# A change to a kernel

A Trainium2 kernel in raw Bass for eight cores. Each change is traced through the code before it is run; then its result is given, and at the end why.

## The inputs

From the reference program:

~~~python
kernel_name = 'mk_xattn_ffn_d2_seqx_r8_2bdd24'
~~~

The reference program's inputs, by name, type and shape, before any split over the cores:

~~~text
x: float32 [4, 256, 256]
ctx_1024: float32 [4, 256, 128]
mask_BxS2_bf1: bool [4, 256]
L0_xattn_Wq: float32 [256, 2048]
L0_xattn_Wk: float32 [128, 1024]
L0_xattn_Wv: float32 [128, 1024]
L0_xattn_Wo: float32 [2048, 256]
L0_ffn_gate_w: float32 [8, 256]
L0_ffn_w_gate: float32 [8, 256, 176]
L0_ffn_w_up: float32 [8, 256, 176]
L0_ffn_w_down: float32 [8, 176, 256]
L0_ffn_shgate_w: float32 [256]
L0_ffn_shw_gate: float32 [256, 352]
L0_ffn_shw_up: float32 [256, 352]
L0_ffn_shw_down: float32 [352, 256]
L1_xattn_in_proj_w: float32 [256, 128]
L1_xattn_conv_w: float32 [256, 1, 4]
L1_xattn_conv_b: float32 [256]
L1_xattn_x_proj_w: float32 [40, 256]
L1_xattn_dt_proj_w: float32 [256, 8]
L1_xattn_dt_proj_b: float32 [256]
L1_xattn_A_log: float32 [256, 16]
L1_xattn_D: float32 [256]
L1_ffn_gate_w: float32 [256, 768]
L1_ffn_up_w: float32 [256, 768]
L1_ffn_down_w: float32 [768, 256]
L1_ffn_gate_scale: float32 [768]
L1_ffn_up_scale: float32 [768]
L1_ffn_down_scale: float32 [256]
~~~

## The kernel

This version passes the check below. Parts that the changes do not touch are left out, as marked.

~~~python
import math
from contextlib import ExitStack
import concourse.bass as bass
from concourse import mybir
F32 = mybir.dt.float32
BF16 = mybir.dt.bfloat16
U8 = mybir.dt.uint8
I32 = mybir.dt.int32
ALU = mybir.AluOpType
ACT = mybir.ActivationFunctionType
AX = mybir.AxisListType
P = 128
CORES = 8
B, T, D = 4, 256, 256
C = 128
HEADS, G = 16, 8
DB = D // P
ST = T // P
TB = T // P
OWN, OTHER = 0, 1
E, HE, HS = 8, 176, 352
CH = 2 * HE
CHUNKS = (E * HE + HS) // CH
CB = -(-CH // P)
CH_LAST = CH - (CB - 1) * P
DOWN_AT = 2 * DB * CH
# ... lines 27 to 29 left out
PART1 = DB * HID1
ROUND = 768
ROUNDS = 3 * PART1 // ROUND
NS, RANK, TAPS = 16, 8, 4
XP = RANK + 2 * NS
ET = 2
PAIRS = NS // 2
BC = 4
BC_TURNS = 2
EPS = 1e-5
MASKED = 1e30
LOG1P = [0.9999999705406568, -0.49999501516786626, 0.3331927134249427, -0.2484436989243044, 0.19111431080478863,
         -0.13674769705383674, 0.07836166801762622, -0.02958850739253811, 0.005253457797007794]
SMALL = [
    ("ident", P), ("in_w", ET * P), ("conv_w", ET * TAPS), ("conv_b", ET), ("xp_w", ET * XP), ("dt_w", ET * P), ("dt_b", ET),
    ("a_log", ET * NS), ("d_skip", ET), ("past_flag", 1), ("xp_scale", 1),
    ("g_scale", J1), ("u_scale", J1), ("route_w", DB * 10), ("lower", E * E),
]
EARLY = 4
SMALL_AT = {}
SMALL_COLS = 0
# ... lines 51 to 53 left out
PAIR_IN_ROUND = (None, None, 0, 1, 2, 3, 4, 5)
FILLS = 8
FILL_BANK = (5, 6, 7, 5, 6, 7, 5, 6)
SHARED = CHUNKS - 1
CHUNK_ORDER = (SHARED, 0, 1, 2, 3)
ITEMS = [(OTHER, k) for k in CHUNK_ORDER] + [(OWN, k) for k in CHUNK_ORDER]
ITEMS_OF = [[m for m, (tb, _) in enumerate(ITEMS) if tb == block] for block in (OWN, OTHER)]
ROUND_ORDER = (4, 5, 0, 1, 2, 3)
ROUND_STEPS = [(n, step) for n in ROUND_ORDER for step in range(4)]
ROUND_AT_ITEM = (0, 3, 3, 1, 3, 4, 3, 3, 4, 0)
assert sum(ROUND_AT_ITEM) == len(ROUND_STEPS)
ROUNDER = 1.5 * 2.0 ** 20
WARM = (4, 4, 1)
WARM_START = 5
ROWS_AT_ITEM = (3, 5)
MARKS_AT_ITEM = (4, 6)
RESIDUAL_AT_ITEM = 7
def build_program(nc, x, ctx_t, ctx_seq, wkv, wq, wo, ffn0, ffn1, small, mask, down_scale, bc_rows, out):
    stack = ExitStack()
    with stack:
        def sb(name, shape, dt=F32):
            return stack.enter_context(nc.sbuf_tensor(name, shape, dt))
        def sem(name):
            return stack.enter_context(nc.semaphore(name))
        sm = sb("sm", [P, SMALL_COLS])
        xs = sb("xs", [P, TB, D])
        ctx = sb("ctx", [P, T])
        seq = sb("seq", [P, T])
# ... lines 82 to 84 left out
        wkv_sb = w0[CHUNK_ORDER[-1]][:, 0:2 * G * P]
        raw1 = [sb(f"raw1_{n}", [P, PART1])[:, :] for n in ("gate", "up", "down")]
        mask_row = sb("mask_row", [1, T], U8)
        mask_f = sb("mask_f", [1, T])
# ... lines 89 to 93 left out
        PR = 2
# ... lines 95 to 103 left out
        xn = sb("xn", [P, TB, D])
        bn = sb("bn", [P, TB, 6])
        mv = sb("mv", [P, TB, 2])
        rstd = sb("rstd", [P, TB])
        shift = sb("shift", [P, TB])
        neg_half = sb("neg_half", [P, TB])
        xc_th = sb("xc_th", [P, 2, ET, T])
        xc, th = xc_th[:, 0, :, :], xc_th[:, 1, :, :]
        expo = xc_th[:, :, :, :].rearrange("p a e l -> p (a e l)")[:, 0:ROUND]
        uu = sb("uu", [P, ET, T])
        dtt = sb("dtt", [P, ET, T])
# ... lines 115 to 117 left out
        ypair = sb("ypair", [P, 2, ET, P])
        ys = sb("ys", [P, ET, P])
        yz = sb("yz", [P, ET, P])
        xp_rows = sb("xp_rows", [XP, T])
        b_rows = sb("b_rows", [P, BC_TURNS * BC, T])
        c_rows = sb("c_rows", [P, BC_TURNS * BC, P])
        acoef = sb("acoef", [P, ET, NS])
        dhalf = sb("dhalf", [P, ET])
        lg = sb("lg", [P, 10])
        ex = sb("ex", [P, TB, 10])
        gt, eq = sb("gt", [P, E, E]), sb("eq", [P, E, E])
        rk = sb("rk", [P, E])
        r1 = sb("r1", [P, 1])
        cm = sb("cm", [P, TB, 10])
        gcoef = sb("gcoef", [P, J1])
        bases = sb("bases", [P, E + 1])
        lx = sb("lx", [P, E])
        largest = sb("largest", [P, 2, ROUNDS])
        nan_flag = sb("nan_flag", [P, 1])
        HID, HT = 4, 2
        hid = prob[:, :, :, :, :].rearrange("p a h t n -> p (a h t n)")[:, 0:HID * CB * P].rearrange("p (k n) -> p k n", k=HID)
        kt_flat = kt[:, :, :].rearrange("p g t -> p (g t)")
        nan_part = [kt_flat[:, i * ROUND:(i + 1) * ROUND] for i in range(2)]
        hidt = pt[:, :, :, :, :].rearrange("p a s h t -> p (a s h t)")[:, 0:HT * CB * P].rearrange("p (k b t) -> p k b t", k=HT, b=CB)
        qt_flat = qt[:, :, :, :].rearrange("p a h t -> p (a h t)")
        x_left = qt_flat[:, 0:D].rearrange("p (d t) -> p d t", d=DB)
        x_parts = [qt_flat[:, D + i * P:D + (i + 1) * P].bitcast(BF16).rearrange("p (d t) -> p d t", d=DB) for i in range(3)]
        ring_flat = ring[:, :, :, :, :].rearrange("p a n e l -> p (a n e l)")
        hid1 = ring_flat[:, 0:HID1].rearrange("p (j n) -> p j n", j=J1)
        round16 = [raw1[k].bitcast(BF16) for k in range(2)]
        bank = [stack.enter_context(nc.psum_tensor(f"bank{i}", [P, 512], F32)) for i in range(8)]
        sums = [bank[1], bank[0]]
        misc = bank[1]
        tile1 = lambda n, j, count=1: bank[2 + 2 * (j // 2) + n][:, j % 2 * P:(j % 2 + count) * P]
        kt_fill = lambda i: kt[:, 2 * i:2 * i + 2, :].rearrange("p g t -> p (g t)")
        vv_fill = lambda i: vv[:, (i - 4) // 2, (i - 4) % 2 * 512:((i - 4) % 2 + 1) * 512]
        def small_(name):
            a, b = SMALL_AT[name]
            return sm[:, a:b]
        ident, in_w, xp_w, dt_w = (small_(n) for n in ("ident", "in_w", "xp_w", "dt_w"))
        conv_w, conv_b, dt_b, d_skip = (small_(n) for n in ("conv_w", "conv_b", "dt_b", "d_skip"))
        past_flag, route_w = small_("past_flag"), small_("route_w")
        early_in, small_in, seq_in, ctx_in, x_in, wv_in, mask_in, dsc_in, wo_in = (
            sem(n) for n in ("early_in", "small_in", "seq_in", "ctx_in", "x_in", "wv_in", "mask_in", "dsc_in", "wo_in"))
        wk_in = [sem(f"wk_in{i}") for i in range(2)]
        wq_in = [sem(f"wq_in{i}") for i in range(3)]
        w0_in = [sem(f"w0_in{k}") for k in range(CHUNKS)]
        ffn1_in = [sem(f"ffn1_in{i}") for i in range(3)]
        rows_out, out_done = sem("rows_out"), sem("out_done")
        bc_in = [sem(f"bc_in{i}") for i in range(NS // BC)]
        a_chain, v_chain, g_chain = sem("a_chain"), sem("v_chain"), sem("g_chain")
        mv_ready, rstd_ready, xn_ready, z_shift, xt_filled, xt_ready = (
            sem(n) for n in ("mv_ready", "rstd_ready", "xn_ready", "z_shift", "xt_filled", "xt_ready"))
        in_filled, conv_done, pre_tanh, pre_u, xp_filled, xp_ready, dt_filled, dt_read, pre_e, dt_ready, a_exp, coef_ready = (
            sem(n) for n in ("in_filled", "conv_done", "pre_tanh", "pre_u", "xp_filled", "xp_ready", "dt_filled",
                             "dt_read", "pre_e", "dt_ready", "a_exp", "coef_ready"))
        da_zero, da_ready, dbu_ready, scanned, times_c, y_init, y_added, y_done, yz_ready, yt_filled = (
            sem(n) for n in ("da_zero", "da_ready", "dbu_ready", "scanned", "times_c", "y_init", "y_added", "y_done", "yz_ready", "yt_filled"))
        fill_done, fill_copied, mbias_ready, many_ready, ones_ready, mask_cast, mask_spread = (
            sem(n) for n in ("fill_done", "fill_copied", "mbias_ready", "many_ready", "ones_ready", "mask_cast", "mask_spread"))
        q_filled, q_ready = sem("q_filled"), sem("q_ready")
        s_filled, s_masked, p_exp, p_norm, t_filled, pt_ready, v_filled, ot_ready = (
            sem(n) for n in ("s_filled", "s_masked", "p_exp", "p_norm", "t_filled", "pt_ready", "v_filled", "ot_ready"))
        o_summed = [sem("o_summed_own"), sem("o_summed_other")]
        xs_kept = sem("xs_kept")
        lg_filled, lg_copied, lg_ready, lg_exp, shared_exp, pad_zero = (
            sem(n) for n in ("lg_filled", "lg_copied", "lg_ready", "lg_exp", "shared_exp", "pad_zero"))
# ... lines 185 to 189 left out
        g1_filled, u1_filled, h1_silu, h1_ready, d1_done, out_ready = (
            sem(n) for n in ("g1_filled", "u1_filled", "h1_silu", "h1_ready", "d1_done", "out_ready"))
        LN_ATT, LN_MOE_OTHER, LN_MOE_OWN, LN_Z_OTHER, LN_Z_OWN, LN_FP8 = range(6)
        XN_ATT, XN_OTHER, XN_OWN, XN_FP8 = range(4)
        XT_ATT, XT_OTHER, XT_OWN, XT_FP8 = range(4)
        side = lambda tb: 1 if tb == OTHER else 2
        BOTH = (OWN, OTHER)
        block = stack.enter_context(nc.Block())
        @block.sync
        def _(sp):
            sp.dma_start(xs[:, :, :], x).then_inc(x_in, 16)
            sp.dma_start(ctx[:, :], ctx_t).then_inc(ctx_in, 16)
            sp.dma_start(wkv_sb[:, 0:2 * P], wkv[:, 0:2 * P]).then_inc(wk_in[0], 16)
# ... lines 203 to 207 left out
            def bc_load(k):
                n, turn = slice(k * BC, (k + 1) * BC), slice(k % BC_TURNS * BC, (k % BC_TURNS + 1) * BC)
                if k >= BC_TURNS:
                    sp.wait_ge(times_c, (k - BC_TURNS + 1) * BC // 2)
                sp.dma_start(b_rows[:, turn, :], bc_rows[n, :].unsqueeze(0).to_broadcast([P, BC, T])).then_inc(bc_in[k], 16)
                sp.dma_start(c_rows[:, turn, :], own_c[n, :].unsqueeze(0).to_broadcast([P, BC, P])).then_inc(bc_in[k], 16)
            def w0_load(k):
                sp.dma_start(w0[k][:, :], ffn0[k]).then_inc(w0_in[k], 16)
# ... lines 216 to 234 left out
            sp.wait_ge(out_ready, 1)
            sp.dma_start(out, xs[:, OWN, :]).then_inc(out_done, 16)
            sp.wait_ge(out_done, 16)
        @block.tensor
        def _(pe):
            mm, transpose = nc.tensor.matmul, nc.tensor.transpose
            def ln_transpose(n, target, blocks):
                pe.wait_ge(xn_ready, n + 1)
                for d in range(DB):
                    for i, tb in enumerate(blocks):
                        at = (d * len(blocks) + i) * P
                        last = transpose(target[:, at:at + P], xn[:, tb, d * P:(d + 1) * P], ident)
                last.then_inc(xt_filled, 1)
            def fill(i):
# ... lines 249 to 254 left out
                if i < 4:
                    pe.wait_ge(wk_in[i > 0], 16)
                    for g in (2 * i, 2 * i + 1):
                        last = mm(b[:, g % 2 * T:(g % 2 + 1) * T], wkv_sb[:, g * P:(g + 1) * P], ctx[:, :], start=True, stop=True)
                else:
                    t, half = divmod(i - 4, 2)
                    pe.wait_ge(wv_in, 16)
                    last = mm(b[:, :], ctx[:, t * P:(t + 1) * P], wkv_sb[:, G * P + half * 512:G * P + (half + 1) * 512],
                              start=True, stop=True)
                last.then_inc(fill_done, 1)
            def keep_clock(n):
                for _ in range(n):
                    mm(bank[2][:, 0:P], ident, ident, start=True, stop=True)
            def dt_rows():
                pe.wait_ge(pre_u, ET)
                pe.wait_ge(small_in, 16)
                for e in range(ET):
                    last = mm(misc[0:XP, 0:T], xp_w[:, e * XP:(e + 1) * XP], uu[:, e, :], start=e == 0, stop=e == ET - 1)
                last.then_inc(xp_filled, 1)
            def dt_steps():
                pe.wait_ge(xp_ready, 1)
                for e in range(ET):
                    last = mm(misc[:, e * T:(e + 1) * T], dt_w[0:RANK, e * P:(e + 1) * P], xp_rows[0:RANK, :], start=True, stop=True)
                last.then_inc(dt_filled, 1)
            def queries(g):
                half, at = divmod(g, G // 2)
                pe.wait_ge(wq_in[2 if half else g > 0], 16)
                if g == 0:
                    pe.wait_ge(xt_ready, XT_ATT + 1)
                else:
                    pe.wait_ge(q_ready, g)
                for h in range(2):
                    w = slice((2 * at + h) * P, (2 * at + h + 1) * P)
                    for d in range(DB):
                        last = mm(bank[2][:, h * T:(h + 1) * T], wq_sb[:, half, d, w], xnt[:, d, :], start=d == 0, stop=d == DB - 1)
                last.then_inc(q_filled, 1)
            def scores(g):
                pe.wait_ge(q_ready, g + 1)
                for h in range(2):
                    if g:
                        pe.wait_ge(s_masked, 2 * (g - 1) + h + 1)
                    if g % 2 == 0 and h == 0:
                        pe.wait_ge(fill_copied, g // 2 + 1)
                    for tb in range(TB):
                        last = mm(bank[3 + h][:, tb * T:(tb + 1) * T], qt[:, g % 2, h, tb * P:(tb + 1) * P], kt[:, g, :], start=True, stop=True)
                    last.then_inc(s_filled, 1)
            def prob_transposes(g):
                for h in range(2):
                    if g == 0:
                        pe.wait_ge(fill_copied, FILLS - 1 + h)
                    else:
                        pe.wait_ge(pt_ready, 2 * (g - 1) + h + 1)
                    pe.wait_ge(p_norm, 2 * g + h + 1)
                    for s in range(ST):
                        for tb in range(TB):
                            at = (s * TB + tb) * P
                            last = transpose(bank[5 + h][:, at:at + P], prob[:, g % PR, h, tb, s * P:(s + 1) * P], ident)
                    last.then_inc(t_filled, 1)
            def values(g):
                pe.wait_ge(pt_ready, 2 * (g + 1))
                if g:
                    pe.wait_ge(ot_ready, g)
                else:
                    pe.wait_ge(fill_copied, FILLS)
                for s in range(ST):
                    last = mm(bank[7][:, :], vv[:, s, g * P:(g + 1) * P], pt[:, g % 2, s, :, :].rearrange("p h t -> p (h t)"),
                              start=s == 0, stop=s == ST - 1)
                last.then_inc(v_filled, 1)
            def outputs(g, tb):
                pe.wait_ge(ot_ready, g + 1)
                if g == 0:
                    pe.wait_ge(wo_in, 16)
                    pe.wait_ge(dt_read, ET)
                for h in range(2):
                    last = mm(sums[tb][:, 0:D], ot[:, g, h, tb * P:(tb + 1) * P], wo_sb[:, 2 * g + h, :],
                              start=g == 0 and h == 0, stop=g == G - 1 and h == 1)
                last.then_inc(o_summed[tb], 1)
            pe.wait_ge(zeros_ready, 1)
            for _ in range(WARM_START):
                mm(bank[2][:, 0:D], yz[:, 0, :], yz[:, :, :].rearrange("p e l -> p (e l)"), start=True, stop=True)
            pe.wait_ge(early_in, 16)
            pe.wait_ge(seq_in, 16)
            for e in range(ET):
                last = mm(misc[:, e * T:(e + 1) * T], in_w[:, e * P:(e + 1) * P], seq[:, :], start=True, stop=True)
            last.then_inc(in_filled, 1)
            ln_transpose(XN_ATT, bank[0], BOTH)
            pe.wait_ge(ones_ready, 1)
            pe.wait_ge(mask_cast, 1)
            mm(bank[7][:, 0:T], ones_row[:, :], mask_f[:, :], start=True, stop=True).then_inc(mask_spread, 1)
            pe.wait_ge(ctx_in, 16)
            fill(0)
            queries(0)
            for r in range(G):
# ... lines 348 to 367 left out
                if r >= 2:
                    outputs(r - 2, OTHER)
            prob_transposes(G - 1)
            values(G - 2)
            outputs(2, OWN)
            values(G - 1)
            outputs(G - 2, OTHER)
            outputs(G - 1, OTHER)
            for g in range(3, G - 1):
                outputs(g, OWN)
            def tokens_of(tb):
                ln_transpose(XN_OTHER if tb == OTHER else XN_OWN, bank[6], (tb,))
            def logits_of(tb):
                pe.wait_ge(xt_ready, 1 + side(tb))
                for d in range(DB):
                    last = mm(sums[tb][:, 0:10], xnt[:, d, tb * P:(tb + 1) * P], route_w[:, d * 10:(d + 1) * 10], start=d == 0, stop=d == DB - 1)
                last.then_inc(lg_filled, 1)
            def gate_up(m):
                tb, k = ITEMS[m]
                pe.wait_ge(w0_in[k], 16)
                if m >= 2:
                    pe.wait_ge(h_ready, m - 1)
                for n, filled in enumerate((g_filled, u_filled)):
                    for d in range(DB):
                        at = (n * DB + d) * CH
                        last = mm(bank[2 + 2 * n + m % 2][:, 0:CH], xnt[:, d, tb * P:(tb + 1) * P], w0[k][:, at:at + CH],
                                  start=d == 0, stop=d == DB - 1)
                    last.then_inc(filled, 1)
            def hid_transposes(m):
                pe.wait_ge(h_ready, m + 1)
                if m >= 2:
                    pe.wait_ge(ht_ready, m - 1)
                if m == 0:
                    pe.wait_ge(pad_zero, 1)
                for n in range(CB):
                    last = transpose(bank[6 + m % 2][:, n * P:(n + 1) * P], hid[:, m % HID, n * P:(n + 1) * P], ident)
                last.then_inc(ht_filled, 1)
            def down(m):
                tb, k = ITEMS[m]
                pe.wait_ge(ht_ready, m + 1)
                if m == ITEMS_OF[tb][0]:
                    pe.wait_ge(lg_copied, side(tb))
                for n in range(CB):
                    rows = P if n < CB - 1 else CH_LAST
                    last = mm(sums[tb][:, 0:D], hidt[0:rows, m % HT, n, :], w0[k][0:rows, DOWN_AT + n * D:DOWN_AT + (n + 1) * D],
                              start=m == ITEMS_OF[tb][0] and n == 0, stop=m == ITEMS_OF[tb][-1] and n == CB - 1)
                last.then_inc(d_done, 1)
            tokens_of(OTHER)
            outputs(G - 1, OWN)
            logits_of(OTHER)
            M = len(ITEMS)
            for m in range(M):
                gate_up(m)
                if m == 2:
                    pe.wait_ge(ht_ready, 1)
                    tokens_of(OWN)
                if m == 3:
                    logits_of(OWN)
                if m == M - 1:
                    mm(sums[OWN][:, 0:D], ident, xs[:, OWN, :], start=False, stop=False)
                if m >= 1:
                    hid_transposes(m - 1)
                if m >= 2:
                    down(m - 2)
            hid_transposes(M - 1)
            down(M - 2)
            down(M - 1)
            keep_clock(WARM[0])
            pe.wait_ge(xs_kept, 1)
            mm(bank[0][:, 0:D], ident, xs[:, OWN, :], start=True, stop=False)
            for e in (OTHER, OWN):
                pe.wait_ge(yz_ready, 1 if e == OTHER else 2)
                last = mm(bank[0][:, e * P:(e + 1) * P], yz[:, e, :], ident, start=False, stop=e == OWN)
            last.then_inc(yt_filled, 1)
            keep_clock(WARM[1])
            pe.wait_ge(xs_kept, 2)
            mm(bank[0][:, 0:D], ident, xs[:, OWN, :], start=True, stop=False)
            ln_transpose(XN_FP8, misc, (OWN,))
            keep_clock(WARM[2])
            pe.wait_ge(round_step, len(ROUND_STEPS))
            def hidden_part(pair, n, i):
                if i:
                    pe.wait_ge((x_middle, x_low)[i - 1], 1)
                for j in (2 * pair, 2 * pair + 1):
                    for d in range(DB):
                        at = 2 * d * ROUND + j * P
                        last = mm(tile1(n, j), round16[n][:, at:at + P], x_parts[i][:, d, :],
                                  start=i == 0 and d == 0 and j % 2 == 0, stop=i == 2 and d == DB - 1 and j % 2 == 1)
                if i == 2:
                    last.then_inc((g1_filled, u1_filled)[n], 1)
            pe.wait_ge(xt_ready, XT_FP8 + 1)
            for pair in range(2):
                for n in range(2):
                    hidden_part(pair, n, 0)
            for pair in range(J1 // 2):
                for n in range(2):
                    for i in range(0 if pair == 2 else 1, 3):
                        hidden_part(pair, n, i)
            pe.wait_ge(down_ready, 2)
            for j in range(J1):
                pe.wait_ge(h1_ready, j // 2 + 1)
                last = mm(bank[0][:, 0:D], hid1[:, j, :], raw1[2][:, j * D:(j + 1) * D], start=False, stop=j == J1 - 1)
            last.then_inc(d1_done, 1)
        @block.scalar
        def _(act):
            chain = [0]
            def link(ins):
                chain[0] += 1
                ins.then_inc(a_chain, 1)
                act.wait_ge(a_chain, chain[0])
            def copy(dst, src, scale=1.0):
                return nc.scalar.activation(dst, src, ACT.Copy, scale=scale)
# ... lines 480 to 484 left out
            def fill_copy(i):
                act.wait_ge(fill_done, i + 1)
                if i < 4:
                    copy(kt_fill(i), bank[FILL_BANK[i]][:, :]).then_inc(fill_copied, 1)
                else:
                    if i == 4:
                        act.wait_ge(many_ready, 1)
                    copy(vv_fill(i), bank[FILL_BANK[i]][:, :], scale=mask_any[:, 0:1]).then_inc(fill_copied, 1)
            def q_copy(g):
                act.wait_ge(q_filled, g + 1)
                if g >= 2:
                    act.wait_ge(s_filled, 2 * (g - 1))
                copy(qt[:, g % 2, :, :].rearrange("p h t -> p (h t)"), bank[2][:, :]).then_inc(q_ready, 1)
            def softplus_parts():
                act.wait_ge(dt_filled, 1)
                for e in range(ET):
                    last = nc.scalar.activation(th[:, e, :], misc[:, e * T:(e + 1) * T], ACT.Abs, bias=dt_b[:, e:e + 1])
                link(last)
                nc.scalar.activation(dtt[:, :, :], th[:, :, :], ACT.Exp, scale=-1.0).then_inc(pre_e, 1)
                for e in range(ET):
                    nc.scalar.activation(xc[:, e, :], misc[:, e * T:(e + 1) * T], ACT.Relu, bias=dt_b[:, e:e + 1]).then_inc(dt_read, 1)
            def own_inputs():
                act.wait_ge(coef_ready, 1)
                for e in range(ET):
                    nc.scalar.activation(ys[:, e, :], uu[:, e, T - P:T], ACT.Copy, scale=dhalf[:, e:e + 1]).then_inc(y_init, 1)
            def decay(p, i):
                v = 2 * p + i
                if p == 0 and i == 0:
                    act.wait_ge(dt_ready, 1)
                    act.wait_ge(da_zero, 1)
                if p >= 2 and i == 0:
                    act.wait_ge(scanned, p - 1)
                for e in range(ET):
                    nc.scalar.activation(da[:, p % 2, i, e, 1:T], dtt[:, e, 1:T], ACT.Exp, scale=acoef[:, e, v:v + 1]).then_inc(da_ready, 1)
            def prob_exp(g, h):
                act.wait_ge(s_masked, 2 * g + h + 1)
                for tb in range(TB):
                    i = (2 * g + h) * TB + tb
                    p = prob[:, g % PR, h, tb, :]
                    last = nc.scalar.activation(p, p, ACT.Exp, bias=s_min[:, i:i + 1], scale=-1.0, accum_out=s_sum[:, i:i + 1])
                last.then_inc(p_exp, 1)
            def pt_copy(g):
                for h in range(2):
                    act.wait_ge(t_filled, 2 * g + h + 1)
                    if g >= 2 and h == 0:
                        act.wait_ge(v_filled, g - 1)
                    copy(pt[:, g % 2, :, h, :], bank[5 + h][:, :].rearrange("p (s t) -> p s t", s=ST)).then_inc(pt_ready, 1)
            def ot_copy(g):
                act.wait_ge(v_filled, g + 1)
                copy(ot[:, g, :, :].rearrange("p h t -> p (h t)"), bank[7][:, :]).then_inc(ot_ready, 1)
# ... lines 535 to 538 left out
            def input_tanh(e):
                act.wait_ge(conv_done, e + 1)
                nc.scalar.activation(th[:, e, :], xc[:, e, :], ACT.Tanh, scale=0.5).then_inc(pre_tanh, 1)
# ... lines 542 to 547 left out
            for r in range(G):
                pair = PAIR_IN_ROUND[r + 1] if r + 1 < G else None
                prob_exp(r, 0)
                if r == 0:
# ... lines 552 to 581 left out
            def tokens_copy(tb):
                act.wait_ge(xt_filled, (XT_OTHER if tb == OTHER else XT_OWN) + 1)
                copy(xnt[:, :, tb * P:(tb + 1) * P], bank[6][:, 0:D].rearrange("p (d t) -> p d t", d=DB)).then_inc(xt_ready, 1)
            def hid_silu(m):
                act.wait_ge(g_filled, m + 1)
                if m == 0:
                    act.wait_ge(pad_zero, 1)
                if m >= HID:
                    act.wait_ge(ht_filled, m - HID + 1)
                nc.scalar.activation(hid[:, m % HID, 0:CH], bank[2 + m % 2][:, 0:CH], ACT.Silu).then_inc(h_silu, 1)
            def hid_copy(m):
                act.wait_ge(ht_filled, m + 1)
                if m >= HT:
                    act.wait_ge(d_done, m - HT + 1)
                copy(hidt[:, m % HT, :, :].rearrange("p b t -> p (b t)"), bank[6 + m % 2][:, 0:CB * P]).then_inc(ht_ready, 1)
            def z_gate(tb):
                act.wait_ge(z_shift, side(tb))
                if tb == OWN:
                    act.wait_ge(xs_kept, 1)
                nc.scalar.activation(yz[:, tb, :], xs[:, tb, 0:P], ACT.Silu, scale=rstd[:, tb:tb + 1], bias=shift[:, tb:tb + 1]).then_inc(z_silu, 1)
            def scale_rows(half):
                n = ROUND_ORDER[half]
                act.wait_ge(round_step, ROUND_STEPS.index((n, 3)) + 1)
                w = raw1[2][:, half * PART1 // 2:(half + 1) * PART1 // 2]
                link(nc.scalar.activation(nan_part[half], w, ACT.Identity, scale=7.3e35))
                for j in range(half * J1 // 2, (half + 1) * J1 // 2):
                    w = raw1[2][:, j * D:(j + 1) * D]
                    last = nc.scalar.activation(w, w, ACT.Identity, scale=small_("u_scale")[:, j:j + 1])
                last.then_inc(down_by_row, 1)
# ... lines 611 to 629 left out
        def _(dve):
            v_ = nc.vector
            chain = [0]
            def link(ins):
                chain[0] += 1
                ins.then_inc(v_chain, 1)
                dve.wait_ge(v_chain, chain[0])
            def statistics(n, blocks, source=None):
                for tb in blocks:
                    last = v_.bn_stats(bn[:, tb, :], xs[:, tb, :] if source is None else source)
                link(last)
                for tb in blocks:
                    last = v_.bn_aggr(mv[:, tb, :], bn[:, tb, :])
                link(last)
                at = slice(blocks[0], blocks[-1] + 1)
                v_.tensor_scalar(rstd[:, at].unsqueeze(2), mv[:, at, 1:2], EPS, None, ALU.add).then_inc(mv_ready, 1)
            def norm_shift(tb, n):
                dve.wait_ge(rstd_ready, n + 1)
                v_.scalar_tensor_tensor(shift[:, tb:tb + 1], mv[:, tb, 0:1], -1.0, rstd[:, tb:tb + 1], ALU.mult, ALU.mult).then_inc(z_shift, 1)
            def normalise(n, blocks):
                dve.wait_ge(rstd_ready, n + 1)
                for tb in blocks:
                    last = v_.tensor_scalar(xn[:, tb, :], xs[:, tb, :], mv[:, tb, 0:1], rstd[:, tb:tb + 1], ALU.subtract, ALU.mult)
                last.then_inc(xn_ready, 1)
            def conv(e):
                dve.wait_ge(in_filled, 1)
                w = conv_w[:, e * TAPS:(e + 1) * TAPS]
                i = misc[:, e * T:(e + 1) * T]
                link(v_.tensor_scalar(xc[:, e, :], i, w[:, TAPS - 1:TAPS], conv_b[:, e:e + 1], ALU.mult, ALU.add))
                for back in range(1, TAPS):
                    o = xc[:, e, back:T]
                    last = v_.scalar_tensor_tensor(o, i[:, 0:T - back], w[:, TAPS - 1 - back:TAPS - back], o, ALU.mult, ALU.add)
                    if back < TAPS - 1:
                        link(last)
                last.then_inc(conv_done, 1)
            def gated_inputs(e):
                dve.wait_ge(pre_tanh, e + 1)
                v_.scalar_tensor_tensor(uu[:, e, :], th[:, e, :], 1.0, xc[:, e, :], ALU.add, ALU.mult).then_inc(pre_u, 1)
            def coefficients():
                dve.wait_ge(a_exp, 1)
                v_.tensor_scalar(acoef[:, :, :], acoef[:, :, :], -1.0, None, ALU.mult)
                v_.tensor_scalar(gcoef[:, :], small_("g_scale"), -1.0, None, ALU.mult)
                v_.tensor_scalar(dhalf[:, :], d_skip, 0.5, None, ALU.mult).then_inc(coef_ready, 1)
            def mask_parts():
                dve.wait_ge(mask_spread, 1)
                v_.reduce_max(mask_any[:, :], bank[7][:, 0:T], AX.X).then_inc(many_ready, 1)
                v_.tensor_scalar(mask_bias[:, :], bank[7][:, 0:T], 1.0, MASKED, ALU.subtract, ALU.mult).then_inc(mbias_ready, 1)
            SOFTPLUS_AT = (0, 3, 6, len(LOG1P))
            def softplus(part):
                if part == 0:
                    dve.wait_ge(pre_e, 1)
                for c in LOG1P[::-1][SOFTPLUS_AT[part]:SOFTPLUS_AT[part + 1]]:
                    if c == LOG1P[-1]:
                        link(v_.tensor_scalar(dtu[:, :, :], dtt[:, :, :], c, None, ALU.mult))
                    else:
                        link(v_.scalar_tensor_tensor(dtu[:, :, :], dtu[:, :, :], c, dtt[:, :, :], ALU.add, ALU.mult))
            def steps_of_time():
                dve.wait_ge(dt_read, ET)
                link(v_.tensor_tensor(dtt[:, :, :], dtu[:, :, :], xc[:, :, :], ALU.add))
                v_.scalar_tensor_tensor(dtu[:, :, 0:T - P], dtt[:, :, 0:T - P], past_flag, uu[:, :, 0:T - P], ALU.mult, ALU.mult)
                v_.tensor_tensor(dtu[:, :, T - P:T], dtt[:, :, T - P:T], uu[:, :, T - P:T], ALU.mult).then_inc(dt_ready, 1)
            def scan(p):
                chained = ring[:, p % 2, :, :, :].rearrange("p n e l -> p (n e l)")
                dve.wait_ge(da_ready, 2 * ET * (p + 1))
                dve.wait_ge(dbu_ready, p + 1)
                v_.tensor_tensor_scan(chained, da[:, p % 2, :, :, :].rearrange("p n e l -> p (n e l)"), chained, 0.0,
                                      ALU.mult, ALU.add).then_inc(scanned, 1)
            def multiply_c(p):
                dve.wait_ge(scanned, p + 1)
                own = ring[:, p % 2, :, :, T - P:T]
                at = 2 * p % (BC_TURNS * BC)
                v_.tensor_tensor(own if p else ypair[:, :, :, :], own, c_rows[:, at:at + 2, :].unsqueeze(2).to_broadcast([P, 2, ET, P]),
                                 ALU.mult).then_inc(times_c, 1)
            def sum_y():
                dve.wait_ge(y_init, ET)
                dve.wait_ge(y_added, PAIRS - 1)
                link(v_.tensor_tensor(ys[:, :, :], ys[:, :, :], ypair[:, 0, :, :], ALU.add))
                v_.tensor_tensor(ys[:, :, :], ys[:, :, :], ypair[:, 1, :, :], ALU.add).then_inc(y_done, 1)
            def mask_scores(g):
                if g == 0:
                    dve.wait_ge(mbias_ready, 1)
                for h in range(2):
# ... lines 712 to 714 left out
                    for tb in range(TB):
                        i = (2 * g + h) * TB + tb
                        last = v_.tensor_tensor_reduce(
                            out=prob[:, g % PR, h, tb, :], in0=bank[3 + h][:, tb * T:(tb + 1) * T], in1=mask_bias[:, :],
                            scale=-(float(P) ** -0.5), scalar=3.0e38, op0=ALU.add, op1=ALU.min, accum_out=s_min[:, i:i + 1])
                    last.then_inc(s_masked, 1)
            def normalise_scores(g):
                i = 2 * TB * g
                dve.wait_ge(p_exp, 2 * (g + 1))
                link(v_.reciprocal(s_inv[:, i:i + 2 * TB], s_sum[:, i:i + 2 * TB]))
                for h in range(2):
                    for tb in range(TB):
                        n = i + h * TB + tb
                        p = prob[:, g % PR, h, tb, :]
                        last = v_.tensor_scalar(p, p, s_inv[:, n:n + 1], None, ALU.mult)
                    last.then_inc(p_norm, 1)
            def rounding(i):
                n, step = ROUND_STEPS[i]
                k, at = divmod(n * ROUND, PART1)
                w = raw1[k][:, at:at + ROUND]
                if step == 0:
                    dve.wait_ge(ffn1_in[k], 16)
                if i:
                    dve.wait_ge(round_step, i)
                if step == 0:
                    last = v_.tensor_scalar(expo.bitcast(I32), w.bitcast(I32), 0x7F800000, None, ALU.bitwise_and)
                elif step == 1:
                    last = v_.tensor_scalar(expo, expo, 2.0 ** -6, ROUNDER, ALU.max, ALU.mult)
                elif step == 2:
                    last = v_.tensor_tensor_reduce(out=w, in0=w, in1=expo, scale=1.0, scalar=0.0, op0=ALU.add, op1=ALU.max,
                                                   accum_out=largest[:, 0, n:n + 1])
                else:
                    rounded = round16[k][:, 2 * at:2 * at + ROUND] if k < 2 else w
                    last = v_.tensor_tensor_reduce(out=rounded, in0=expo, in1=w, scale=1.0, scalar=0.0, op0=ALU.subtract, op1=ALU.max,
                                                   accum_out=largest[:, 1, n:n + 1])
                last.then_inc(round_step, 1)
            def mark_overflow(half):
                dve.wait_ge(down_by_row, half + 1)
                w = raw1[2][:, half * PART1 // 2:(half + 1) * PART1 // 2]
                link(v_.scalar_tensor_tensor(w, nan_part[half], 0.0, w, ALU.mult, ALU.add))
            def scale_columns():
                dve.wait_ge(dsc_in, 16)
                for half in range(2):
                    w = raw1[2][:, half * PART1 // 2:(half + 1) * PART1 // 2].rearrange("p (j d) -> p j d", d=D)
                    v_.tensor_tensor(w, w, dscale[:, :].unsqueeze(1).to_broadcast([P, J1 // 2, D]), ALU.mult).then_inc(down_ready, 1)
            def overflow_flag():
                dve.wait_ge(round_step, len(ROUND_STEPS))
                both = largest[:, :, 0:2 * PART1 // ROUND]
                link(v_.tensor_scalar(both[:, 0, :], both[:, 0, :], 256.0 * ROUNDER, None, ALU.subtract))
                link(v_.tensor_tensor(both[:, 0, :], both[:, 0, :], both[:, 1, :], ALU.max))
                link(v_.reduce_max(nan_flag[:, :], both[:, 0, :], AX.X))
                v_.tensor_scalar(nan_flag[:, :], nan_flag[:, :], 7.3e35, 0.0, ALU.mult, ALU.mult).then_inc(nan_ready, 1)
            def heads_sum(tb, n):
                dve.wait_ge(o_summed[tb], G)
                link(v_.tensor_tensor(xs[:, tb, :], xs[:, tb, :], sums[tb][:, 0:D], ALU.add))
                statistics(n, (tb,))
            dve.wait_ge(x_in, 16)
            statistics(LN_ATT, BOTH)
            normalise(LN_ATT, BOTH)
            dve.wait_ge(early_in, 16)
            conv(0)
            conv(1)
            mask_parts()
            gated_inputs(0)
            gated_inputs(1)
            for r in range(G):
                pair = PAIR_IN_ROUND[r]
                mask_scores(r)
                if r == 0:
                    coefficients()
                    normalise_scores(0)
                    softplus(0)
                if r == 1:
                    softplus(1)
                    normalise_scores(1)
                    softplus(2)
                    steps_of_time()
                if pair is not None:
                    scan(pair)
                if r >= 2:
                    normalise_scores(r)
                if pair is not None:
                    multiply_c(pair)
            scan(PAIRS - 2)
            heads_sum(OTHER, LN_MOE_OTHER)
            normalise(LN_MOE_OTHER, (OTHER,))
            multiply_c(PAIRS - 2)
            scan(PAIRS - 1)
            def gates(tb):
                dve.wait_ge(lg_filled, side(tb))
                if tb == OTHER:
                    dve.wait_ge(silu_loaded, 1)
                v_.tensor_copy(lg[:, :], sums[tb][:, 0:10]).then_inc(lg_copied, 1)
                dve.wait_ge(lg_copied, side(tb))
                logits = lg[:, 0:E]
                a = logits.unsqueeze(1).to_broadcast([P, E, E])
                c = logits.unsqueeze(2).to_broadcast([P, E, E])
                link(v_.reduce_max(r1[:, :], logits, AX.X))
                v_.tensor_scalar(lx[:, :], logits, r1[:, 0:1], None, ALU.subtract).then_inc(lg_ready, 1)
                v_.tensor_tensor(gt[:, :, :], a, c, ALU.is_gt)
                link(v_.tensor_tensor(eq[:, :, :], a, c, ALU.is_equal))
                eq_flat = eq[:, :, :].rearrange("p e j -> p (e j)")
                link(v_.tensor_tensor(eq_flat, eq_flat, small_("lower"), ALU.mult))
                link(v_.tensor_tensor(gt[:, :, :], gt[:, :, :], eq[:, :, :], ALU.add))
                dve.wait_ge(shared_exp, side(tb))
                e = ex[:, tb, E:E + 1]
                v_.reduce_sum(rk[:, :], gt[:, :, :], AX.X)
                link(v_.tensor_scalar(e, e, 1.0, None, ALU.add))
                v_.tensor_scalar(rk[:, :], rk[:, :], 1.5, None, ALU.is_lt)
                v_.reciprocal(cm[:, tb, E:E + 1], e).then_inc(cm_ready, 1)
                dve.wait_ge(cm_ready, 2 * side(tb) - 1)
                dve.wait_ge(lg_exp, side(tb))
                weights = ex[:, tb, 0:E]
                link(v_.tensor_tensor(weights, weights, rk[:, :], ALU.mult))
                link(v_.reduce_sum(r1[:, :], weights, AX.X))
                link(v_.reciprocal(r1[:, :], r1[:, :]))
                v_.tensor_scalar(cm[:, tb, 0:E], weights, r1[:, 0:1], None, ALU.mult).then_inc(cm_ready, 1)
            def hidden(m):
                tb, k = ITEMS[m]
                dve.wait_ge(h_silu, m + 1)
                dve.wait_ge(u_filled, m + 1)
                dve.wait_ge(cm_ready, 2 * side(tb) - (k == SHARED))
                for e, lo, hi in [(2 * k, 0, HE), (2 * k + 1, HE, CH)] if k != SHARED else [(E, 0, CH)]:
                    last = v_.scalar_tensor_tensor(hid[:, m % HID, lo:hi], hid[:, m % HID, lo:hi], cm[:, tb, e:e + 1],
                                                   bank[4 + m % 2][:, lo:hi], ALU.mult, ALU.mult)
                last.then_inc(h_ready, 1)
            def keep_residual(n, source):
                statistics(n, (OWN,), source)
                v_.tensor_copy(xs[:, OWN, :], source).then_inc(xs_kept, 1)
                dve.wait_ge(xs_kept, 1 if n == LN_Z_OWN else 2)
            def residual(tb, n):
                dve.wait_ge(d_done, ITEMS_OF[tb][-1] + 1)
                if tb == OTHER:
                    link(v_.tensor_tensor(xs[:, tb, :], xs[:, tb, :], sums[tb][:, 0:D], ALU.add))
                    statistics(n, (tb,))
                else:
                    keep_residual(n, sums[OWN][:, 0:D])
            def gate_y(tb):
                g = yz[:, tb, :]
                dve.wait_ge(y_done, 1)
                dve.wait_ge(z_silu, side(tb))
                v_.tensor_tensor(g, g, ys[:, tb, :], ALU.mult).then_inc(yz_ready, 1)
            gates(OTHER)
            for m in range(len(ITEMS)):
                hidden(m)
                if m == 0:
                    heads_sum(OWN, LN_MOE_OWN)
                    multiply_c(PAIRS - 1)
                if m == 1:
                    normalise(LN_MOE_OWN, (OWN,))
                if m == 3:
                    gates(OWN)
                for i in range(ROUND_AT_ITEM[m]):
                    rounding(sum(ROUND_AT_ITEM[:m]) + i)
                if m in MARKS_AT_ITEM:
                    mark_overflow(MARKS_AT_ITEM.index(m))
                if m == RESIDUAL_AT_ITEM:
                    residual(OTHER, LN_Z_OTHER)
            norm_shift(OTHER, LN_Z_OTHER)
            sum_y()
            gate_y(OTHER)
            scale_columns()
            residual(OWN, LN_Z_OWN)
            norm_shift(OWN, LN_Z_OWN)
            gate_y(OWN)
            overflow_flag()
            dve.wait_ge(yt_filled, 1)
            keep_residual(LN_FP8, bank[0][:, 0:D])
            normalise(LN_FP8, (OWN,))
            dve.wait_ge(xt_ready, XT_FP8 + 1)
            link(v_.tensor_tensor(x_left, misc[:, 0:D].rearrange("p (d t) -> p d t", d=DB), x_parts[0], ALU.subtract))
            v_.tensor_copy(x_parts[1], x_left).then_inc(x_middle, 1)
            dve.wait_ge(x_middle, 1)
            v_.tensor_tensor(x_parts[2], x_left, x_parts[1], ALU.subtract).then_inc(x_low, 1)
            for j in range(0, J1, 2):
                dve.wait_ge(h1_silu, j + 2)
                both = hid1[:, j:j + 2, :].rearrange("p j t -> p (j t)")
                dve.wait_ge(u1_filled, j // 2 + 1)
                v_.tensor_tensor(both, both, tile1(1, j, 2), ALU.mult).then_inc(h1_ready, 1)
            dve.wait_ge(d1_done, 1)
            v_.tensor_copy(xs[:, OWN, :], bank[0][:, 0:D]).then_inc(out_ready, 1)
        @block.gpsimd
        def _(pool):
            gp = nc.gpsimd
            chain = [0]
            def link(ins):
                chain[0] += 1
                ins.then_inc(g_chain, 1)
                pool.wait_ge(g_chain, chain[0])
            gp.memset(yz[:, :, :], 0.0).then_inc(zeros_ready, 1)
            gp.memset(ones_row[:, :], 1.0).then_inc(ones_ready, 1)
            link(gp.memset(neg_half[:, :], -0.5))
            gp.memset(da[:, :, :, :, 0:1], 0.0).then_inc(da_zero, 1)
            gp.memset(bases[:, 0:E], math.e)
            link(gp.memset(bases[:, E:E + 1], 1.0 / math.e))
            def inverse_root(n, first, last):
                pool.wait_ge(mv_ready, n + 1)
                r = rstd[:, first:last + 1]
                gp.tensor_tensor(r, r, neg_half[:, first:last + 1], ALU.pow).then_inc(rstd_ready, 1)
            def times_b(p):
                if p == 0:
                    pool.wait_ge(dt_ready, 1)
                if 2 * p % BC == 0:
                    pool.wait_ge(bc_in[2 * p // BC], 32)
                if p >= 2:
                    pool.wait_ge(times_c, p - 1)
                if p >= 3:
                    pool.wait_ge(y_added, p - 2)
                at = 2 * p % (BC_TURNS * BC)
                gp.tensor_tensor(ring[:, p % 2, :, :, :], dtu[:, :, :].unsqueeze(1).to_broadcast([P, 2, ET, T]),
                                 b_rows[:, at:at + 2, :].unsqueeze(2).to_broadcast([P, 2, ET, T]), ALU.mult).then_inc(dbu_ready, 1)
            def gate_exponentials(tb):
                pool.wait_ge(lg_copied, side(tb))
                gp.tensor_tensor(ex[:, tb, E:E + 1], bases[:, E:E + 1], lg[:, E:E + 1], ALU.pow).then_inc(shared_exp, 1)
                pool.wait_ge(lg_ready, side(tb))
                gp.tensor_tensor(ex[:, tb, 0:E], bases[:, 0:E], lx[:, :], ALU.pow).then_inc(lg_exp, 1)
            def add_y(p):
                pool.wait_ge(times_c, p + 1)
                if p >= 2:
                    pool.wait_ge(y_added, p - 1)
                gp.tensor_tensor(ypair[:, :, :, :], ypair[:, :, :, :], ring[:, p % 2, :, :, T - P:T], ALU.add).then_inc(y_added, 1)
            inverse_root(LN_ATT, OWN, OTHER)
            times_b(0)
            times_b(1)
            times_b(2)
            for p in range(1, PAIRS - 1):
# ... lines 941 to 945 left out
                if p + 2 == PAIRS - 1:
                    pool.wait_ge(t_filled, HEADS)
                    gp.memset(hid[:, :, CH:CB * P], 0.0).then_inc(pad_zero, 1)
                    inverse_root(LN_MOE_OTHER, OTHER, OTHER)
            gate_exponentials(OTHER)
            inverse_root(LN_MOE_OWN, OWN, OWN)
            pool.wait_ge(xn_ready, XN_OWN + 1)
            add_y(PAIRS - 1)
            gate_exponentials(OWN)
            inverse_root(LN_Z_OTHER, OTHER, OTHER)
            inverse_root(LN_Z_OWN, OWN, OWN)
            inverse_root(LN_FP8, OWN, OWN)
def kernel(x, ctx_1024, mask_BxS2_bf1, L0_xattn_Wq, L0_xattn_Wk, L0_xattn_Wv, L0_xattn_Wo, L0_ffn_gate_w, L0_ffn_w_gate,
           L0_ffn_w_up, L0_ffn_w_down, L0_ffn_shgate_w, L0_ffn_shw_gate, L0_ffn_shw_up, L0_ffn_shw_down,
# ... lines 960 to 966 left out
    def blocks(w):
        n = w.shape[0] // P
        return w.reshape(n, P, -1).transpose(1, 0, 2).reshape(P, -1)
    def swapped(w, half, axis):
        return np.roll(np.asarray(w), -P * half, axis=axis)
# ... lines 972 to 980 left out
    route[:, E] = np.asarray(L0_ffn_shgate_w)
    lower = np.broadcast_to((np.arange(E)[None, :] < np.arange(E)[:, None]).astype(f32).reshape(1, E * E), (P, E * E))
    xp_scale = np.full((P, 1), 0.5, f32)
    xp_scale[RANK:RANK + NS] = 0.25
    def weights(half):
        own = lambda w, axis=0: swapped(w, half, axis)
        dt_w[:RANK] = own(L1_xattn_dt_proj_w).T
        parts = {
            "ident": np.eye(P, dtype=f32), "in_w": own(L1_xattn_in_proj_w).T, "xp_w": blocks(own(np.asarray(L1_xattn_x_proj_w).T)), "dt_w": dt_w,
            "a_log": blocks(own(L1_xattn_A_log)), "conv_w": blocks(own(np.asarray(L1_xattn_conv_w).reshape(ET * P, TAPS))),
            "conv_b": blocks(own(L1_xattn_conv_b)[:, None]), "dt_b": blocks(own(L1_xattn_dt_proj_b)[:, None]),
            "d_skip": blocks(own(L1_xattn_D)[:, None]), "g_scale": blocks(np.asarray(L1_ffn_gate_scale)[:, None]),
            "u_scale": blocks(np.asarray(L1_ffn_up_scale)[:, None]), "route_w": blocks(own(route)), "lower": lower, "xp_scale": xp_scale,
            "past_flag": np.full((P, 1), half, f32),
        }
# ... lines 996 to 1008 left out
    for core in range(CORES):
# ... lines 1010 to 1019 left out
    args = [nc.dram_tensor(name, a.shape, mybir.dt.from_np(a.dtype), kind="ExternalInput").ap() for name, a in given[0].items()]
    out = nc.dram_tensor("out", (P, D), F32, kind="ExternalOutput").ap()
    bc_rows = nc.dram_tensor("bc_rows", (2 * NS, T), F32, kind="Internal").ap()
# ... lines 1023 to 1026 left out
~~~

## The check

Each version is built for the chip and then run in the instruction-level simulator with its race detector on. The run must end, and the outputs must be finite and agree with the reference within bounds. A version can fail by a data race, a semaphore race, a deadlock, NaN or inf, wrong values, a read of memory that it has not written, or a refusal by the build. The simulator fills memory that was never written with NaN and refuses most reads of bytes that still belong to an earlier tile.

## Change 1, to the kernel above

~~~diff
--- before.py
+++ after.py
@@ -148,6 +148,7 @@
         bank = [stack.enter_context(nc.psum_tensor(f"bank{i}", [P, 512], F32)) for i in range(8)]
         sums = [bank[1], bank[0]]
         misc = bank[1]
+        channels_of = [bank[0][:, 0:P], bank[6][:, 0:P]]
         tile1 = lambda n, j, count=1: bank[2 + 2 * (j // 2) + n][:, j % 2 * P:(j % 2 + count) * P]
         kt_fill = lambda i: kt[:, 2 * i:2 * i + 2, :].rearrange("p g t -> p (g t)")
         vv_fill = lambda i: vv[:, (i - 4) // 2, (i - 4) % 2 * 512:((i - 4) % 2 + 1) * 512]
@@ -434,13 +435,13 @@
             down(M - 1)
             keep_clock(WARM[0])
             pe.wait_ge(xs_kept, 1)
-            mm(bank[0][:, 0:D], ident, xs[:, OWN, :], start=True, stop=False)
             for e in (OTHER, OWN):
-                pe.wait_ge(yz_ready, 1 if e == OTHER else 2)
-                last = mm(bank[0][:, e * P:(e + 1) * P], yz[:, e, :], ident, start=False, stop=e == OWN)
-            last.then_inc(yt_filled, 1)
+                channels = channels_of[e]
+                mm(channels, ident, xs[:, OWN, e * P:(e + 1) * P], start=True, stop=False)
+                pe.wait_ge(yz_ready, side(e))
+                mm(channels, yz[:, e, :], ident, start=False, stop=True).then_inc(yt_filled, 1)
             keep_clock(WARM[1])
-            pe.wait_ge(xs_kept, 2)
+            pe.wait_ge(xs_kept, 3)
             mm(bank[0][:, 0:D], ident, xs[:, OWN, :], start=True, stop=False)
             ln_transpose(XN_FP8, misc, (OWN,))
             keep_clock(WARM[2])
@@ -757,11 +758,13 @@
                 for half in range(2):
                     w = raw1[2][:, half * PART1 // 2:(half + 1) * PART1 // 2].rearrange("p (j d) -> p j d", d=D)
                     v_.tensor_tensor(w, w, dscale[:, :].unsqueeze(1).to_broadcast([P, J1 // 2, D]), ALU.mult).then_inc(down_ready, 1)
-            def overflow_flag():
+            def overflow_largest():
                 dve.wait_ge(round_step, len(ROUND_STEPS))
                 both = largest[:, :, 0:2 * PART1 // ROUND]
                 link(v_.tensor_scalar(both[:, 0, :], both[:, 0, :], 256.0 * ROUNDER, None, ALU.subtract))
                 link(v_.tensor_tensor(both[:, 0, :], both[:, 0, :], both[:, 1, :], ALU.max))
+            def overflow_flag():
+                both = largest[:, :, 0:2 * PART1 // ROUND]
                 link(v_.reduce_max(nan_flag[:, :], both[:, 0, :], AX.X))
                 v_.tensor_scalar(nan_flag[:, :], nan_flag[:, :], 7.3e35, 0.0, ALU.mult, ALU.mult).then_inc(nan_ready, 1)
             def heads_sum(tb, n):
@@ -838,17 +841,24 @@
                     last = v_.scalar_tensor_tensor(hid[:, m % HID, lo:hi], hid[:, m % HID, lo:hi], cm[:, tb, e:e + 1],
                                                    bank[4 + m % 2][:, lo:hi], ALU.mult, ALU.mult)
                 last.then_inc(h_ready, 1)
-            def keep_residual(n, source):
-                statistics(n, (OWN,), source)
-                v_.tensor_copy(xs[:, OWN, :], source).then_inc(xs_kept, 1)
-                dve.wait_ge(xs_kept, 1 if n == LN_Z_OWN else 2)
             def residual(tb, n):
                 dve.wait_ge(d_done, ITEMS_OF[tb][-1] + 1)
                 if tb == OTHER:
                     link(v_.tensor_tensor(xs[:, tb, :], xs[:, tb, :], sums[tb][:, 0:D], ALU.add))
                     statistics(n, (tb,))
                 else:
-                    keep_residual(n, sums[OWN][:, 0:D])
+                    statistics(n, (tb,), sums[OWN][:, 0:D])
+                    v_.tensor_copy(xs[:, OWN, :], sums[OWN][:, 0:D]).then_inc(xs_kept, 1)
+            def last_statistics():
+                dve.wait_ge(yt_filled, 1)
+                v_.bn_stats(bn[:, OTHER, :], channels_of[OTHER])
+                v_.tensor_copy(xs[:, OWN, OTHER * P:(OTHER + 1) * P], channels_of[OTHER]).then_inc(xs_kept, 1)
+                dve.wait_ge(yt_filled, 2)
+                link(v_.bn_stats(bn[:, OWN, :], channels_of[OWN]))
+                link(v_.bn_aggr(mv[:, OWN, :], bn[:, :, :].rearrange("p a n -> p (a n)")))
+                v_.tensor_scalar(rstd[:, OWN:OWN + 1], mv[:, OWN, 1:2], EPS, None, ALU.add).then_inc(mv_ready, 1)
+                v_.tensor_copy(xs[:, OWN, OWN * P:(OWN + 1) * P], channels_of[OWN]).then_inc(xs_kept, 1)
+                dve.wait_ge(xs_kept, 3)
             def gate_y(tb):
                 g = yz[:, tb, :]
                 dve.wait_ge(y_done, 1)
@@ -875,11 +885,11 @@
             gate_y(OTHER)
             scale_columns()
             residual(OWN, LN_Z_OWN)
+            overflow_largest()
             norm_shift(OWN, LN_Z_OWN)
+            overflow_flag()
             gate_y(OWN)
-            overflow_flag()
-            dve.wait_ge(yt_filled, 1)
-            keep_residual(LN_FP8, bank[0][:, 0:D])
+            last_statistics()
             normalise(LN_FP8, (OWN,))
             dve.wait_ge(xt_ready, XT_FP8 + 1)
             link(v_.tensor_tensor(x_left, misc[:, 0:D].rearrange("p (d t) -> p d t", d=DB), x_parts[0], ALU.subtract))
~~~

### Trace

1. Hunks in order.
 - Adds `channels_of = [bank[0][:, 0:P], bank[6][:, 0:P]]`, indexed by OWN=0, OTHER=1.
 - PE tail: one bank 0 group of 256 columns becomes two groups of 128, bank 6 (OTHER) then bank 0 (OWN). `yt_filled` rises twice, and the later `xs_kept` wait goes from 2 to 3.
 - `overflow_flag` is split. `overflow_largest` holds the `round_step` wait and two links on `largest`.
 - `keep_residual` is removed. `residual(OWN)` keeps statistics and copy without the `xs_kept` wait. `last_statistics` is new, over `bn`, `mv`, `rstd`, `xs`, banks 0 and 6.
 - The DVE tail is reordered: `overflow_largest`, `norm_shift`, `overflow_flag`, `gate_y(OWN)`, `last_statistics`.

2. Values in the PE groups. Trip 1 has e=OTHER=1: `mm(channels, ident, xs[:, OWN, 128:256], start=True, stop=False)` into bank 6 columns 0:128, then `yz[:, 1, :]` transposed is added with `start=False`. Trip 2 has e=0: bank 0 columns 0:128 get `xs[:, OWN, 0:128]` plus `yz[:, 0, :]` transposed. The old form put `yz[:, e]` at columns `e * P` of the full row, so each half carries the same sum. Each group opens with its own start in its own bank, and the Trainium skill's page on PSUM says start clears the bits of that bank over the written quadrants, so neither clears the other. Both operands are fp32 in SBUF and the output is 512 bytes, inside one bank.

3. Is bank 6 free when PE writes it? Its prior use is `hid_transposes(m)` with `bank[6 + m % 2]`: m=8 uses bank 6, m=9 uses bank 7. ACT reads bank 6 in `hid_copy(8)`, which raises `ht_ready` to 9. `down(8)` waits for 9 and `down(9)` for 10, both ahead of the new matmuls on PE. The tokens copies from bank 6 precede those. Bank 6 is free.

4. Is bank 0 free? `sums = [bank[1], bank[0]]`, so bank 0 is `sums[OTHER]`, last read by `residual(OTHER)` at item 7 on DVE. PE waits `xs_kept >= 1`, which comes from the later DVE copy in `residual(OWN)`. That copy reads bank 1, and `misc` (bank 1) is overwritten only by `ln_transpose(XN_FP8, ...)` much later.

5. Does losing `dve.wait_ge(xs_kept, 1 ...)` expose a read of `xs`? After the copy DVE runs `overflow_largest` (largest), `norm_shift` (mv, rstd, shift), `overflow_flag` (largest, nan_flag) and `gate_y(OWN)` (yz, ys). None touches `xs`. The next DVE write of `xs` follows `dve.wait_ge(yt_filled, 1)`; that increment comes from PE after PE waited `xs_kept >= 1`, so the old write has completed.

6. First half: DVE writes `xs[:, OWN, 128:256]` while PE may be running trip 2. Does PE still read those columns? Trip 1's identity matmul was their reader and precedes the matmul carrying `yt_filled`; the TensorE page states that matmuls complete in program order. Trip 2 reads columns 0:128 only, which DVE writes after `yt_filled >= 2`. ACT's `z_gate(OWN)` reads `xs[:, OWN, 0:P]`, and `gate_y(OWN)` waited for `z_silu` 2 before that. Both writes are ordered.

7. PSUM neighbours. After `yt_filled` = 1 DVE reads bank 6 while PE writes bank 0; after 2 DVE reads bank 0 while PE runs `keep_clock` in bank 2. PE rewrites bank 0 after `xs_kept >= 3`. Bank 6 is rewritten as `tile1(0, 4)` = bank 2+4+0 in `hidden_part(2, 0, ...)`, behind the same wait of 3. The bn_stats readers of both banks sit before those copies in DVE's FIFO, and the OWN one is linked as well.

8. `xs_kept` by count: residual copy 1, OTHER half 2, OWN half 3. PE waits 1 then 3, ACT waits 1, DVE waits 3. Could increment 2 overtake ACT's wait for 1? It follows `gate_y(OWN)`, which needed the `z_silu` that ACT raised after that wait. PE's wait for 1 precedes `yt_filled` 1. All three increments come from DVE.

9. `last_statistics` data. `v_.bn_stats(bn[:, OTHER, :], ...)` is not linked itself. Can bn_aggr read it stale? A copy follows, then a wait on `yt_filled` 2, then `link(v_.bn_stats(bn[:, OWN, :], ...))`. The PSUM page gives VectorE as strict FIFO, and the wait on the linked later instruction covers the earlier one; the DVE page also says one intervening op removes the stale read. bn_aggr then reads `bn` as [P, 12], both records of 6 written. The two records each describe 128 channels, so their aggregate is mean and variance over 256. `bn` is contiguous [P, 2, 6], so the rearrange is plain. The Trainium skill does not state bn_aggr's group rule; the six-wide records laid end to end are what its input needs if it takes several groups. This leaves a small doubt.

10. Overwrites of old statistics: `bn[:, OTHER]` was last read by the linked bn_aggr of LN_Z_OTHER; `mv[:, OWN]` by `norm_shift(OWN)` on DVE, closed by the link in `overflow_flag` behind it. `rstd[:, OWN]` was last read by `norm_shift` and by ACT's z_gate, closed by `z_silu` 2. The new rstd reads `mv` after a link. `mv_ready` reaches 6, `inverse_root(LN_FP8)` waits 6, and `normalise(LN_FP8)` waits `rstd_ready` 6. Pool had already passed its wait for 5, since `norm_shift(OWN)` waited `rstd_ready` 5.

11. Can `normalise` read stale `xs`? `dve.wait_ge(xs_kept, 3)` stands before it and both half copies count. PE's reload of bank 0 from `xs` waits for 3 too, before `ln_transpose(XN_FP8, ...)` waits `xn_ready` 4.

12. Overflow split: `largest` has both operations linked before `reduce_max`, with `norm_shift` in between. `both` is redefined inside `overflow_flag`, so the name resolves. `nan_ready` now fires earlier and needs only `round_step` 24, met by DVE's own rounding calls before. No wait cycle: `norm_shift(OWN)` needs Pool's `rstd_ready` 5, and Pool needs only `mv_ready` 5 from `residual(OWN)`. ACT's order in lines 611 to 629 is left out; an earlier `nan_ready` cannot starve it.

13. Deadlock over the PE and DVE exchange: PE trip 1 needs `xs_kept` 1 and `yz_ready` 1; trip 2 needs `yz_ready` 2, raised by `gate_y(OWN)` before DVE waits on `yt_filled`. DVE waits 1 then 2, PE waits 3 afterwards. This is a straight line. Removed `keep_residual` has no remaining printed caller, and `side` is defined before the block.

14. Weighing: no fault was found. The riskiest new access is DVE's write of `xs[:, OWN, 128:256]` beside PE's second group; it is closed by `dve.wait_ge(yt_filled, 1)` and by the second group reading only `e * P:(e + 1) * P` with e=0. What remains open is bn_aggr over twelve values and the hidden ACT lines. The forecast is a pass.

Verdict before the run: it passes the check (chance of passing: 92 in 100).

### Result

The version passed the check. It also gave the right result on a Trainium2 chip.

## Why change 1 passed

A near version failed with a data race:

~~~text
PsumBankConflict: PSUM bank conflict (core 0): DVE READ(bank0) and the earlier PE WRITE(bank0) both use PSUM bank 0, partitions 0-31, and nothing orders them: the earlier instruction is PE instruction #320 and engine DVE is only synchronized with PE instructions through #319.
Prior Instruction I-600 :  PE Matmult out=[dt.float32@bank0_set:[[512, 128], [1, 128]]] in=[dt.float32@xs_set:[[512, 128], [1, 128]], dt.float32@sm_set:[[864, 128], [1, 128]]] start_tensor_calc=True stop_tensor_calc=False tile_size=(128, 128) tile_position=(0, 0) 
[cut]
~~~

From that version to this one:

~~~diff
--- before.py
+++ after.py
@@ -149,4 +149,5 @@
         sums = [bank[1], bank[0]]
         misc = bank[1]
+        channels_of = [bank[0][:, 0:P], bank[6][:, 0:P]]
         tile1 = lambda n, j, count=1: bank[2 + 2 * (j // 2) + n][:, j % 2 * P:(j % 2 + count) * P]
         kt_fill = lambda i: kt[:, 2 * i:2 * i + 2, :].rearrange("p g t -> p (g t)")
@@ -436,10 +437,10 @@
             pe.wait_ge(xs_kept, 1)
             for e in (OTHER, OWN):
-                channels = bank[0][:, e * P:(e + 1) * P]
+                channels = channels_of[e]
                 mm(channels, ident, xs[:, OWN, e * P:(e + 1) * P], start=True, stop=False)
                 pe.wait_ge(yz_ready, side(e))
                 mm(channels, yz[:, e, :], ident, start=False, stop=True).then_inc(yt_filled, 1)
             keep_clock(WARM[1])
-            pe.wait_ge(xs_kept, 2)
+            pe.wait_ge(xs_kept, 3)
             mm(bank[0][:, 0:D], ident, xs[:, OWN, :], start=True, stop=False)
             ln_transpose(XN_FP8, misc, (OWN,))
@@ -851,11 +852,12 @@
             def last_statistics():
                 dve.wait_ge(yt_filled, 1)
-                v_.bn_stats(bn[:, OTHER, :], bank[0][:, OTHER * P:(OTHER + 1) * P])
+                v_.bn_stats(bn[:, OTHER, :], channels_of[OTHER])
+                v_.tensor_copy(xs[:, OWN, OTHER * P:(OTHER + 1) * P], channels_of[OTHER]).then_inc(xs_kept, 1)
                 dve.wait_ge(yt_filled, 2)
-                link(v_.bn_stats(bn[:, OWN, :], bank[0][:, OWN * P:(OWN + 1) * P]))
+                link(v_.bn_stats(bn[:, OWN, :], channels_of[OWN]))
                 link(v_.bn_aggr(mv[:, OWN, :], bn[:, :, :].rearrange("p a n -> p (a n)")))
                 v_.tensor_scalar(rstd[:, OWN:OWN + 1], mv[:, OWN, 1:2], EPS, None, ALU.add).then_inc(mv_ready, 1)
-                v_.tensor_copy(xs[:, OWN, :], bank[0][:, 0:D]).then_inc(xs_kept, 1)
-                dve.wait_ge(xs_kept, 2)
+                v_.tensor_copy(xs[:, OWN, OWN * P:(OWN + 1) * P], channels_of[OWN]).then_inc(xs_kept, 1)
+                dve.wait_ge(xs_kept, 3)
             def gate_y(tb):
                 g = yz[:, tb, :]
~~~

The most fragile place is the overlap that the split creates. After the first `yt_filled`, DVE reads the OTHER half with `v_.bn_stats(bn[:, OTHER, :], channels_of[OTHER])` and copies it, while PE goes straight on to `mm(channels, ident, xs[:, OWN, e * P:(e + 1) * P], start=True, stop=False)` for OWN. No wait orders the two. `channels_of = [bank[0][:, 0:P], bank[6][:, 0:P]]` keeps them apart: DVE reads bank 6 while PE writes bank 0.

The near version took both halves from `bank[0][:, e * P:(e + 1) * P]`. Its message reports a DVE read of bank 0 against PE instruction #320, a start matmul of 128 columns at the bank's beginning with `xs` as input. That is the OWN identity matmul. DVE was synchronized only through #319. The matmul queued just before the OWN identity matmul is the OTHER one that raised `yt_filled` to 1, and the only DVE read of bank 0 between the waits for `yt_filled` 1 and 2 is the OTHER `bn_stats`. The columns were disjoint, but the PSUM page makes any two engines in one bank and quadrant a collision, and the message names bank 0 and partitions 0-31, not columns.

`xs` stays safe as well: DVE's early copy writes columns 128:256, PE's OWN matmul reads 0:128, and PE's full-row reload waits for `xs_kept` 3.

The trace in hindsight. Steps 2 and 7 decided it: the groups lie in separate banks, and DVE reads bank 6 while PE writes bank 0. Step 6 closed the `xs` overlap by columns. Step 14 ranks that `xs` write as the riskiest access; the near version's run points to the bank overlap, which step 7 had closed. The pass, with the right result on a chip, settles step 9's doubt over `bn_aggr` on two six-value records of 128 channels each. It also settles the left-out ACT lines that step 12 rested on.

To carry over. When a PSUM result is split so that VectorE reads one part while TensorE still fills the next, check that the parts lie in different banks, since disjoint columns of one bank do not suffice, and that the bank borrowed has no earlier reader left.
